# A change to a kernel

A Trainium2 kernel in Tile. Each change is traced through the code before it is run; then its result is given, and at the end why.

## The inputs

From the reference program:

~~~python
kernel_name = 'mk_decoder_postln_d1_seqx_r8_846ae0'
~~~

The reference program's inputs, by name, type and shape:

~~~text
x: float32 [64, 64, 256]
ctx_1024: float32 [64, 64, 128]
fside_BxSx2_0: float32 [64, 64, 2]
L0_attn_norm_w: float32 [256]
L0_attn_in_proj_w: float32 [6448, 256]
L0_attn_conv_w: float32 [3072, 4]
L0_attn_conv_b: float32 [3072]
L0_attn_dt_bias: float32 [48]
L0_attn_A_log: float32 [48]
L0_attn_D_param: float32 [48]
L0_attn_inner_norm_w: float32 [3072]
L0_attn_out_proj_w: float32 [256, 3072]
L0_attn_conv_state: float32 [1, 3072, 3]
L0_attn_ssm_state: float32 [1, 48, 128, 64]
L0_xattn_Wq: float32 [256, 256]
L0_xattn_Wkv: float32 [128, 512]
L0_xattn_Wout: float32 [256, 256]
L0_xattn_bout: float32 [256]
L0_ffn_wq_gate: int32 [704, 256]
L0_ffn_s_gate: float32 [704]
L0_ffn_wq_up: int32 [704, 256]
L0_ffn_s_up: float32 [704]
L0_ffn_wq_down: int32 [256, 704]
L0_ffn_s_down: float32 [256]
~~~

## The kernel

This version passes the check below. Parts that the changes do not touch are left out, as marked.

~~~python
import math
from contextlib import ExitStack
import concourse.bass as bass
import concourse.tile as tile
from concourse import mybir
from concourse.bass import ds, ts
# ... lines 7 to 17 stand in the diff
DI, NH, DH, DST, DCONV = 3072, 48, 64, 128, 4
NC = DI // P
TB = 512
# ... lines 21 to 27 stand in the diff
EPS = 1e-5
ZERO_POINT = 128.0
@with_exitstack
# ... lines 31 to 350 stand in the diff
    w = ctx.enter_context(tc.tile_pool(name="xa_w", bufs=1))
    NTT = T // P
    wq = w.tile([P, 2, DIM], F32)
    nc.sync.dma_start(out=wq, in_=a["wq"].rearrange("(c p) n -> p c n", p=P))
    wkv = w.tile([P, 2 * DIM], F32)
    nc.sync.dma_start(out=wkv, in_=a["wkv"])
    pos = w.tile([P, NTT, 2], F32)
    nc.sync.dma_start(out=pos, in_=a["pos"].rearrange("(t p) d -> p t d", p=P))
    ctxT = w.tile([P, T], F32)
    for i in range(4):
        nc.scalar.dma_start(out=ctxT[:, ts(i, T // 4)], in_=a["ctxT"][:, ts(i, T // 4)])
    wo = w.tile([P, 2, DIM], F32)
    nc.sync.dma_start(out=wo, in_=a["wo"].rearrange("(c p) n -> p c n", p=P))
    bo = w.tile([P, DIM], F32)
    nc.sync.dma_start(out=bo, in_=a["bo"].to_broadcast([P, DIM]))
    blk16 = w.tile([P, 16], F32)
    nc.gpsimd.memset(blk16, 1.0)
    nc.gpsimd.affine_select(
        out=blk16, in_=blk16, compare_op=ALU.is_ge, fill=0.0, base=0,
        pattern=[[-HD, 16]], channel_multiplier=1,
    )
    nc.gpsimd.affine_select(
        out=blk16, in_=blk16, compare_op=ALU.is_ge, fill=0.0, base=HD - 1,
        pattern=[[HD, 16]], channel_multiplier=-1,
    )
    blk = w.tile([P, 4], F32)
    nc.vector.tensor_reduce(blk, blk16.rearrange("p (r j) -> p j r", j=4), AX.X, ALU.add)
    FREQ = (1.0, 10000.0 ** -0.5)
    ang = w.tile([P, 2, NTT, 2, 2], F32)
    for f in range(2):
        nc.vector.tensor_scalar(ang[:, 0, :, :, f], pos, FREQ[f], None, ALU.mult)
    ang_s = ang[:, 0].rearrange("p t a f -> p (t a f)")
    ang_c = ang[:, 1].rearrange("p t a f -> p (t a f)")
    nc.vector.tensor_scalar(ang_c, ang_s, math.pi / 2, None, ALU.add)
    turns = w.tile([P, 2 * NTT * 4], F32)
    ang_f = ang.rearrange("p s t a f -> p (s t a f)")
    MAGIC = 1.5 * 2.0**23
    HI = 6.28125
    LO = 2.0 * math.pi - HI
    nc.vector.tensor_scalar(turns, ang_f, 1.0 / (2.0 * math.pi), MAGIC, ALU.mult, ALU.add)
    nc.vector.tensor_scalar(turns, turns, MAGIC, None, ALU.subtract)
    nc.vector.scalar_tensor_tensor(ang_f, turns, -HI, ang_f, ALU.mult, ALU.add)
    nc.vector.scalar_tensor_tensor(ang_f, turns, -LO, ang_f, ALU.mult, ALU.add)
    PI_IN = 3.1415925
    nc.vector.tensor_scalar(ang_f, ang_f, PI_IN, -PI_IN, ALU.min, ALU.max)
    cos8 = w.tile([P, NTT * 4, 2], F32)
    sin8 = w.tile([P, NTT * 4, 2], F32)
    for i in range(2):
        nc.scalar.activation(cos8[:, :, i], ang_c, AF.Sin)
    nc.scalar.activation(sin8[:, :, 0], ang_s, AF.Sin, scale=-1.0)
    nc.scalar.activation(sin8[:, :, 1], ang_s, AF.Sin)
    vblk = []
    for i in range(2):
        vt = w.tile([P, 2, XH // 2, 2 * (HD + 1)], F32, tag=f"vblk{i}", name=f"vblk{i}")
        nc.gpsimd.memset(vt, 0.0)
        nc.gpsimd.memset(vt[0:64, :, :, HD : HD + 1], 1.0)
        nc.gpsimd.memset(vt[64:128, :, :, 2 * HD + 1 :], 1.0)
        vblk.append(vt)
    x2p = ctx.enter_context(tc.tile_pool(name="x2", bufs=NB))
    x2 = []
    with ExitStack() as st:
        kp = st.enter_context(tc.tile_pool(name="xa_k", bufs=2))
        p_l = st.enter_context(tc.tile_pool(name="p_l", bufs=2, space=PSUM))
        p_e = st.enter_context(tc.tile_pool(name="p_e", bufs=2, space=PSUM))
        p_m = st.enter_context(tc.tile_pool(name="p_m", bufs=2, space=PSUM))
        def m_tile(shape, name):
            return p_m.tile(shape, F32, tag="m", name=name)
        def stage_qkv(t):
            x = xres[t // NT][:, t % NT, :]
            tp = m_tile([P, 2, P], "x_tp")
            for c in range(2):
                nc.tensor.transpose(tp[:, c, :], x[:, ts(c, P)], ident)
            xT = kp.tile([P, 2, P], F32, tag="xT", name="xT")
            nc.scalar.copy(xT, tp)
            qk = m_tile([P, 2 * XH, HD], "qk")
            qk_f = qk.rearrange("p h d -> p (h d)")
            for c in range(2):
                nc.tensor.matmul(
                    out=qk_f[:, 0:DIM], lhsT=xT[:, c, :], rhs=wq[:, c, :],
                    start=c == 0, stop=c == 1,
                )
            nc.tensor.matmul(
                out=qk_f[:, DIM:], lhsT=ctxT[:, ts(t, P)], rhs=wkv[:, 0:DIM],
                start=True, stop=True,
            )
            cs = cos8.rearrange("p (t j) u -> p t (j u)", j=4)[:, t, None, :]
# ... lines 437 to 439 left out
            nc.vector.tensor_tensor(rot, qk, cs.to_broadcast([P, 2 * XH, HD]), ALU.mult)
            qk_p = qk.rearrange("p h (j u) -> p h j u", u=2)
            sw_p = swp.rearrange("p h (j u) -> p h j u", u=2)
            for i in range(2):
                nc.vector.tensor_tensor(
                    sw_p[:, :, :, i], qk_p[:, :, :, 1 - i],
                    sn[:, :, :, i].to_broadcast([P, 2 * XH, 4]), ALU.mult,
                )
            nc.gpsimd.tensor_tensor(rot, rot, swp, ALU.add)
            vp = m_tile([P, 2, XH // 2, HD], "vp")
            wv = wkv[:, DIM:].rearrange("p (u r d) -> p r u d", r=2, d=HD)
            for r in range(2):
                for b in range(2):
                    nc.tensor.matmul(
                        out=vp[r * S : (r + 1) * S, b],
                        lhsT=ctxT[:, ds(t * P + b * S, S)], rhs=wv[:, r],
# ... lines 456 to 458 left out
            for r in range(2):
                rows = slice(r * S, (r + 1) * S)
                nc.scalar.copy(vb[rows, :, :, ds(r * (HD + 1), HD)], vp[rows])
            tp = m_tile([P, 4, P], "qk_tp")
            rot_f = rot.rearrange("p h d -> p (h d)")
            for c in range(4):
                nc.tensor.transpose(tp[:, c, :], rot_f[:, ts(c, P)], ident)
            qT = kp.tile([P, 2, P], F32, tag="qT", name="qT")
            nc.scalar.copy(qT, tp[:, 0:2, :])
            kb = kp.tile([P, 4, 4, S], F32, tag="kb", name="kb")
            nc.vector.tensor_tensor(
                kb,
                tp[:, 2:4, :].rearrange("p g (b k) -> p (g b) k", k=S)[:, :, None, :]
                .to_broadcast([P, 4, 4, S]),
                blk[:, None, :, None].to_broadcast([P, 4, 4, S]),
                ALU.mult,
            )
            return qT, kb, vb
        def stage_soft(qT, kb):
            halves = []
            for hf in range(2):
                lg = p_l.tile([P, 2, 2, 4 * S], F32, tag="lg", name="lg")
                for g in range(2):
                    for b in range(2):
                        for rr in range(2):
                            r = 2 * hf + rr
                            rows = slice(32 * r, 32 * r + 32)
                            nc.tensor.matmul(
                                out=lg[b * S : (b + 1) * S, rr, g, :],
                                lhsT=qT[rows, g, ts(b, S)],
                                rhs=kb[rows, 2 * g + b].rearrange("p j k -> p (j k)"),
                                start=True, stop=True,
                            )
                lg_v = lg.rearrange("p r g (j k) -> p (r g j) k", k=S)
                mx = kp.tile([P, 16], F32, tag="mx", name="mx")
                nc.vector.tensor_reduce(mx, lg_v, AX.X, ALU.max)
                e = kp.tile([P, 16, S], F32, tag="e", name="e")
                nc.vector.tensor_tensor(
                    e, lg_v, mx[:, :, None].to_broadcast([P, 16, S]), ALU.subtract
                )
                nc.scalar.activation(e, e, AF.Exp, scale=float(HD) ** -0.5)
                halves.append(e)
            return halves
        def stage_av(t, halves, vb, r4):
            eT = kp.tile([P, 16, P], F32, tag="eT", name="eT")
            for hf in range(2):
                for q in range(2):
                    tp = p_e.tile([P, 4, P], F32, tag="e", name="e_tp")
                    for i in range(4):
                        nc.tensor.transpose(
                            tp[:, i, :],
                            halves[hf][:, ds(2 * (4 * q + i), 2), :].rearrange("p h k -> p (h k)"),
                            ident,
                        )
                    nc.scalar.copy(eT[:, ds(8 * hf + 4 * q, 4), :], tp)
            av = m_tile([P, XH, HD + 1], "av")
            av_u = av.rearrange("p (u r) d -> p u (r d)", r=2)
            for r in range(4):
                for g in range(2):
                    for j2 in range(2):
                        u = 8 * g + 2 * r + j2
                        for b in range(2):
                            nc.tensor.matmul(
                                out=av_u[b * S : (b + 1) * S, u, :],
                                lhsT=eT[:, 4 * r + 2 * g + j2, ts(b, S)],
# ... lines 524 to 526 left out
            nc.vector.reciprocal(rc, av[:, :, HD])
            at = kp.tile([P, XH, HD], F32, tag="at", name="at")
            nc.vector.tensor_tensor(
                at, av[:, :, 0:HD], rc[:, :, None].to_broadcast([P, XH, HD]), ALU.mult
            )
            at_f = at.rearrange("p h d -> p (h d)")
            tp = m_tile([P, 2, P], "at_tp")
            for c in range(2):
                nc.tensor.transpose(tp[:, c, :], at_f[:, ts(c, P)], ident)
            atT = kp.tile([P, 2, P], F32, tag="atT", name="atT")
            nc.scalar.copy(atT, tp)
            xb = kp.tile([P, DIM], F32, tag="xb", name="xb")
            nc.gpsimd.tensor_tensor(xb, xres[t // NT][:, t % NT, :], bo, ALU.add)
            ps = m_tile([P, DIM], "wo_ps")
            for c in range(2):
                nc.tensor.matmul(
                    out=ps, lhsT=atT[:, c, :], rhs=wo[:, c, :], start=c == 0, stop=c == 1
                )
            nc.vector.tensor_tensor(r4[:, t % NT, :], ps, xb, ALU.add)
        nxt = stage_qkv(0)
        for t in range(NTT):
            qT, kb, vb = nxt
            halves = stage_soft(qT, kb)
            if t + 1 < NTT:
                nxt = stage_qkv(t + 1)
            if t % NT == 0:
                r4 = kp.tile([P, NT, DIM], F32, tag="r4", name="r4")
            stage_av(t, halves, vb, r4)
            if t % NT == NT - 1:
                x2t = x2p.tile([P, NT, DIM], F32, tag="x2", name="x2t")
                layernorm(kp, r4, x2t)
                x2.append(x2t)
    fw = ctx.enter_context(tc.tile_pool(name="ff_w", bufs=1))
    f1 = ctx.enter_context(tc.tile_pool(name="ff_1", bufs=1))
    fk = ctx.enter_context(tc.tile_pool(name="ff_k", bufs=2))
    p_g = ctx.enter_context(tc.tile_pool(name="p_g", bufs=4, space=PSUM))
    p_t = ctx.enter_context(tc.tile_pool(name="p_t", bufs=2, space=PSUM))
    p_d = ctx.enter_context(tc.tile_pool(name="p_d", bufs=2, space=PSUM))
    def dequantize(wt, qt, sc, n):
        nc.vector.tensor_scalar(wt, qt, -ZERO_POINT, None, ALU.add)
        nc.vector.tensor_tensor(wt, wt, sc[:, None, :].to_broadcast([wt.shape[0], n, sc.shape[-1]]), ALU.mult)
    w_gu = []
    for name in ("gate", "up"):
# ... lines 570 to 572 left out
        nc.sync.dma_start(out=sc, in_=a[f"s_{name}"].to_broadcast([P, HID]))
        wt = fw.tile([P, 2, HID], F32, tag=f"w_{name}", name=f"w_{name}")
        dequantize(wt, qt, sc, 2)
        w_gu.append(wt)
    NF1 = HID // P
    REST = HID - NF1 * P
    qt = f1.tile([P, NF, DIM], I32, tag="q_down", name="q_down")
# ... lines 580 to 582 left out
    nc.sync.dma_start(out=qt[0:REST, NF1, :], in_=a["w_down"][NF1 * P :])
    sc = f1.tile([P, DIM], F32, tag="s_down", name="s_down")
    nc.sync.dma_start(out=sc, in_=a["s_down"].to_broadcast([P, DIM]))
    wd = fw.tile([P, NF, DIM], F32, tag="w_down", name="w_down")
    dequantize(wd[:, 0:NF1, :], qt[:, 0:NF1, :], sc, NF1)
    dequantize(wd[0:REST, NF1:, :], qt[0:REST, NF1:, :], sc[0:REST], 1)
    out_v = out.rearrange("(n t p) d -> n p t d", t=NT, p=P)
    def ff_up(s):
        xT = fk.tile([P, 2, TB], F32, tag="xT", name="xT")
        for c in range(2):
            tp = p_t.tile([P, NT, P], F32, tag="t", name="x_tp")
            for t in range(NT):
                nc.tensor.transpose(tp[:, t, :], x2[s][:, t, ts(c, P)], ident)
            nc.scalar.copy(xT[:, c, :], tp.rearrange("p t d -> p (t d)"))
        hT = fk.tile([P, NF, TB], F32, tag="hT", name="hT")
        for f in range(NF):
            n = P if f < NF1 else REST
            gu = []
            for wt in w_gu:
                ps = p_g.tile([P, TB], F32, tag="g", name="gu_ps")
                for c in range(2):
                    nc.tensor.matmul(
                        out=ps[0:n], lhsT=wt[:, c, ds(f * P, n)], rhs=xT[:, c, :],
                        start=c == 0, stop=c == 1,
                    )
                gu.append(ps)
            sg = fk.tile([P, TB], F32, tag="sg", name="sg")
            nc.scalar.activation(sg[0:n], gu[0][0:n], AF.Silu)
            nc.vector.tensor_tensor(hT[0:n, f, :], sg[0:n], gu[1][0:n], ALU.mult)
        return hT
    def ff_down(s, hT):
        r = fk.tile([P, NT, DIM], F32, tag="r", name="r")
        for t in range(NT):
            ps = p_d.tile([P, DIM], F32, tag="d", name="d_ps")
            for f in range(NF):
                n = P if f < NF1 else REST
                nc.tensor.matmul(
                    out=ps, lhsT=hT[0:n, f, ts(t, P)], rhs=wd[0:n, f, :],
                    start=f == 0, stop=f == NF - 1,
                )
            nc.vector.tensor_tensor(r[:, t, :], ps, x2[s][:, t, :], ALU.add)
        o = fk.tile([P, NT, DIM], F32, tag="o", name="o")
        layernorm(fk, r, o)
        nc.sync.dma_start(out=out_v[s], in_=o)
    hT = ff_up(0)
    for s in range(NB):
        cur = hT
        if s + 1 < NB:
            hT = ff_up(s + 1)
        ff_down(s, cur)
def kernel(**inputs):
    import numpy as _np
    import concourse.bacc as _bacc
    from concourse.bass_utils import run_bass_kernel_spmd as _run
    i = {k: _np.asarray(v) for k, v in inputs.items()}
    def at(name):
# ... lines 639 to 659 stand in the diff
        "bo": i["L0_xattn_bout"].reshape(1, DIM),
        "w_gate": i["L0_ffn_wq_gate"].T,
        "s_gate": i["L0_ffn_s_gate"].reshape(1, HID),
        "w_up": i["L0_ffn_wq_up"].T,
        "s_up": i["L0_ffn_s_up"].reshape(1, HID),
        "w_down": i["L0_ffn_wq_down"].T,
        "s_down": i["L0_ffn_s_down"].reshape(1, DIM),
    }
    nc = _bacc.Bacc("TRN2", target_bir_lowering=False, num_devices=1)
    arrays, args = {}, {}
    for name, v in laid.items():
        v = _np.ascontiguousarray(v)
        arrays[f"in_{name}"] = v
        args[name] = nc.dram_tensor(
            f"in_{name}", v.shape, mybir.dt.from_np(v.dtype), kind="ExternalInput"
        ).ap()
    o = nc.dram_tensor("out_x", (T, DIM), F32, kind="ExternalOutput").ap()
    with tile.TileContext(nc) as tc:
        decoder_kernel(tc, args, o)
    r = _run(nc, [arrays], core_ids=[0])
    return r.results[0]["out_x"].reshape(B, S, DIM)
~~~

## The check

Each version is built for the chip and then run in the instruction-level simulator with its race detector on. The run must end, and the outputs must be finite and agree with the reference within bounds. A version can fail by a data race, a semaphore race, a deadlock, NaN or inf, wrong values, a read of memory that it has not written, or a refusal by the build. The simulator fills memory that was never written with NaN and refuses most reads of bytes that still belong to an earlier tile. Tile gives a tile its slot at its first write; tiles of one tag take their slots in the order in which the code first writes them, while other ready work may be reordered; a deadlock over slots is found when the kernel is built.

## Change 1, to the kernel above

~~~diff
--- before.py
+++ after.py
@@ -7,11 +7,13 @@
 from concourse.masks import make_identity
 from concourse._compat import with_exitstack
 F32 = mybir.dt.float32
+FR = mybir.dt.float32r
 I32 = mybir.dt.int32
 AF = mybir.ActivationFunctionType
 ALU = mybir.AluOpType
 AX = mybir.AxisListType
 PSUM = bass.MemoryType.PSUM
+DRAM = bass.MemoryType.DRAM
 P = 128
 B, S, DIM = 64, 64, 256
 T = B * S
@@ -21,7 +23,6 @@
 NB = T // TB
 NT = TB // P
 NSQ = TB // S
-GRP = 3
 XH, HD = 32, 8
 HID = 704
 NF = 6
@@ -31,320 +32,480 @@
 def decoder_kernel(ctx: ExitStack, tc: tile.TileContext, a: dict, out: bass.AP):
     nc = tc.nc
     const = ctx.enter_context(tc.tile_pool(name="const", bufs=1))
+    dram = ctx.enter_context(tc.tile_pool(name="x1_dram", bufs=1, space=DRAM))
     ident = const.tile([P, P], F32)
     make_identity(nc, ident)
     eps = const.tile([P, 1], F32)
     nc.gpsimd.memset(eps, EPS)
     ones = const.tile([P, 1], F32)
     nc.gpsimd.memset(ones, 1.0)
-    cum_m = const.tile([P, P], F32)
-    nc.gpsimd.memset(cum_m, 1.0)
-    nc.gpsimd.affine_select(
-        out=cum_m, in_=cum_m, compare_op=ALU.is_ge, fill=0.0, base=0,
-        pattern=[[1, P]], channel_multiplier=-1,
-    )
-    nc.gpsimd.memset(cum_m[0:64, 64:128], 0.0)
-    seg_m = const.tile([P, P], F32)
-    nc.gpsimd.memset(seg_m, 1.0)
-    nc.gpsimd.affine_select(
-        out=seg_m, in_=seg_m, compare_op=ALU.is_gt, fill=0.0, base=0,
-        pattern=[[-1, P]], channel_multiplier=1,
-    )
-    nc.gpsimd.memset(seg_m[64:128, 0:64], 0.0)
-    tri = const.tile([P, S], F32)
-    nc.gpsimd.tensor_copy(tri[0:64, :], cum_m[0:64, 0:64])
-    nc.gpsimd.tensor_copy(tri[64:128, :], cum_m[64:128, 64:128])
-    xpool = ctx.enter_context(tc.tile_pool(name="xres", bufs=NB))
-    x_v = a["x"].rearrange("(n t p) d -> n p t d", t=NT, p=P)
-    xres = []
-    for s in range(NB):
-        xt = xpool.tile([P, NT, DIM], F32, tag="xres", name=f"xres{s}")
-        xres.append(xt)
-    nc.sync.dma_start(out=xres[0], in_=x_v[0])
+    x1 = [dram.tile([P, NT, DIM], F32, tag=f"x1_{s}", name=f"x1_{s}") for s in range(NB)]
+    def rsqrt(pool, v, scale, shape, tag):
+        r = pool.tile(shape, F32, tag=tag, name=tag)
+        nc.scalar.activation(r, v, AF.Ln, bias=eps, scale=scale)
+        nc.scalar.activation(r, r, AF.Exp, scale=-0.5)
+        return r
     def layernorm(pool, r, dst):
         st = pool.tile([P, NT, 6], F32, tag="ln_st", name="ln_st")
         mv = pool.tile([P, NT, 2], F32, tag="ln_mv", name="ln_mv")
         for t in range(NT):
             nc.vector.bn_stats(st[:, t, :], r[:, t, :])
             nc.vector.bn_aggr(mv[:, t, :], st[:, t, :])
-        sd = pool.tile([P, NT], F32, tag="ln_sd", name="ln_sd")
-        nc.scalar.activation(sd, mv[:, :, 1], AF.Sqrt, bias=eps)
-        rs = pool.tile([P, NT], F32, tag="ln_rs", name="ln_rs")
-        nc.vector.reciprocal(rs, sd)
+        rs = rsqrt(pool, mv[:, :, 1], 1.0, [P, NT], "ln_rs")
         for t in range(NT):
             nc.vector.tensor_scalar(
                 dst[:, t, :], r[:, t, :], mv[:, t, 0:1], rs[:, t : t + 1],
                 ALU.subtract, ALU.mult,
             )
-    ssm_phase(tc, a, xres, x_v, const, ident, eps, ones, cum_m, seg_m, tri, layernorm)
+    ssm_phase(tc, a, x1, ident, ones, rsqrt, layernorm)
+    xpool = ctx.enter_context(tc.tile_pool(name="xres", bufs=1))
+    xres = []
+    for s in range(NB):
+        xt = xpool.tile([P, NT, DIM], F32, tag=f"xres{s}", name=f"xres{s}")
+        nc.sync.dma_start(out=xt, in_=x1[s])
+        xres.append(xt)
     xattn_ffn_phase(tc, a, xres, out, ident, layernorm)
 @with_exitstack
-def ssm_phase(ctx, tc, a, xres, x_v, const, ident, eps, ones, cum_m, seg_m, tri, layernorm):
+def ssm_phase(ctx, tc, a, x1, ident, ones, rsqrt, layernorm):
     nc = tc.nc
+    V, G, A = nc.vector, nc.gpsimd, nc.scalar
     w = ctx.enter_context(tc.tile_pool(name="ssm_w", bufs=1))
-    def load(name, shape, eng=nc.sync, src=None):
-        t = w.tile(shape, F32, tag=name, name=name)
-        eng.dma_start(out=t, in_=a[name] if src is None else src)
-        return t
-    w_in = a["w_in"].rearrange("(c p) n -> p c n", p=P)
-    norm_w = load("norm_w", [P, 2], nc.scalar)
-    w_bcd = load("w_bcd", [P, 2, 2 * DST + NH], nc.scalar, w_in[:, :, ds(2 * DI, 2 * DST + NH)])
-    dt_b = load("dt_b", [P, NH], nc.scalar, a["dt_b"].to_broadcast([P, NH]))
-    a_log = load("a_log", [P, NH], nc.scalar, a["a_log"].to_broadcast([P, NH]))
-    conv_w = load("conv_w", [P, NC, DCONV], nc.scalar)
-    conv_b = load("conv_b", [P, NC], nc.scalar)
-    conv_s = load("conv_s", [P, NC, DCONV - 1], nc.scalar)
-    d_par = load("d_par", [P, NC], nc.scalar)
-    in_w = load("in_w", [P, NC], nc.scalar)
-    WG = 4
-    CW = DI // WG
-    w_x, w_z = [], []
-    for g in range(WG):
-        w_x.append(load(f"w_x{g}", [P, 2, CW], nc.sync, w_in[:, :, ds(DI + g * CW, CW)]))
-        w_z.append(load(f"w_z{g}", [P, 2, CW], nc.scalar, w_in[:, :, ds(g * CW, CW)]))
-        if g == 0:
-            h0 = load("h0", [P, DI], nc.sync)
-            w_o = load("w_o", [P, NC, DIM], nc.scalar, a["w_o"].rearrange("(c p) d -> p c d", p=P))
-    for s in range(1, NB):
-        nc.sync.dma_start(out=xres[s], in_=x_v[s])
-    for c in range(NC):
-        nc.gpsimd.tensor_scalar(w_o[:, c, :], w_o[:, c, :], in_w[:, c : c + 1], None, ALU.mult)
-    exp_a = w.tile([P, NH], F32)
-    nc.scalar.activation(exp_a, a_log, AF.Exp)
+    wd = ctx.enter_context(tc.tile_pool(name="ssm_wd", bufs=1, space=DRAM))
+    sd_ = ctx.enter_context(tc.tile_pool(name="ssm_sd", bufs=2, space=DRAM))
     sp = ctx.enter_context(tc.tile_pool(name="ssm_s", bufs=2))
-    ap_ = ctx.enter_context(tc.tile_pool(name="ssm_a", bufs=2 * GRP))
-    wk = ctx.enter_context(tc.tile_pool(name="ssm_k", bufs=2))
     fp = ctx.enter_context(tc.tile_pool(name="ssm_f", bufs=1))
-    p_mm = ctx.enter_context(tc.tile_pool(name="p_mm", bufs=3, space=PSUM))
-    p_tr = ctx.enter_context(tc.tile_pool(name="p_tr", bufs=1, space=PSUM))
+    k2 = ctx.enter_context(tc.tile_pool(name="ssm_k2", bufs=2))
+    k3 = ctx.enter_context(tc.tile_pool(name="ssm_k3", bufs=3))
+    k4 = ctx.enter_context(tc.tile_pool(name="ssm_k4", bufs=4))
+    p_mm = ctx.enter_context(tc.tile_pool(name="p_mm", bufs=4, space=PSUM))
     p_y = ctx.enter_context(tc.tile_pool(name="p_y", bufs=1, space=PSUM))
     p_o = ctx.enter_context(tc.tile_pool(name="p_o", bufs=1, space=PSUM))
+    x_v = a["x"].rearrange("(n t p) d -> n p t d", t=NT, p=P)
+    xblk = {}
+    def load_x(s):
+        xblk[s] = sp.tile([P, NT, DIM], F32, tag="x", name="x")
+        nc.sync.dma_start(out=xblk[s], in_=x_v[s])
+    load_x(0)
+    def load(name, shape, bcast=False):
+        t = w.tile(shape, F32, tag=name, name=name)
+        nc.sync.dma_start(out=t, in_=a[name].to_broadcast(shape) if bcast else a[name])
+        return t
+    norm_w = load("norm_w", [P, 2])
+    w_bc = load("w_bc", [P, 2, 2 * DST])
+    w_dt = load("w_dt", [P, 2, NH])
+    dt_b = load("dt_b", [P, NH], True)
+    a_log = load("a_log", [P, NH], True)
+    conv_w = load("conv_w", [P, NC, DCONV])
+    conv_b = load("conv_b", [P, NC])
+    conv_s = load("conv_s", [P, NC, DCONV - 1])
+    d_par = load("d_par", [P, NC, 2, 1], True)
+    in_w = load("in_w", [P, NC])
+    cum_m = w.tile([P, P], F32)
+    G.memset(cum_m, 1.0)
+    G.affine_select(
+        out=cum_m, in_=cum_m, compare_op=ALU.is_ge, fill=0.0, base=0,
+        pattern=[[1, P]], channel_multiplier=-1,
+    )
+    G.memset(cum_m[0:64, 64:128], 0.0)
+    tri = w.tile([P, S], F32)
+    G.tensor_copy(tri[0:64, :], cum_m[0:64, 0:64])
+    G.tensor_copy(tri[64:128, :], cum_m[64:128, 64:128])
+    skip = w.tile([P, NC, 2, S], F32)
+    for b in range(2):
+        rows = slice(b * S, (b + 1) * S)
+        G.tensor_tensor(
+            skip[rows], d_par[rows].to_broadcast([S, NC, 2, S]),
+            ident[rows, None, None, rows].to_broadcast([S, NC, 2, S]), ALU.mult,
+        )
+    def split(hi, lo, v, hi_eng=None):
+        if hi_eng is A:
+            A.copy(hi, v)
+        else:
+            V.tensor_copy(hi, v)
+        V.tensor_tensor(lo, v, hi, ALU.subtract)
+    bc_h = w.tile([P, 2, 2 * DST], FR)
+    bc_l = w.tile([P, 2, 2 * DST], FR)
+    split(bc_h, bc_l, w_bc)
+    exp_a = w.tile([P, NH], F32)
+    A.activation(exp_a, a_log, AF.Exp)
+    G.tensor_scalar(conv_w, conv_w, 0.5, None, ALU.mult)
+    G.tensor_scalar(conv_b, conv_b, 0.5, None, ALU.mult)
+    G.tensor_scalar(in_w, in_w, 0.5, None, ALU.mult)
+    bnd = w.tile([P, NC, DCONV - 1], F32)
+    G.memset(bnd, 0.0)
+    tb = w.tile([P, NC, DCONV - 1], F32)
+    for k in range(DCONV - 1):
+        n = DCONV - 1 - k
+        G.tensor_tensor(
+            tb[:, :, 0:n], conv_s[:, :, k:], conv_w[:, :, k : k + 1].to_broadcast([P, NC, n]),
+            ALU.mult,
+        )
+        G.tensor_tensor(bnd[:, :, 0:n], bnd[:, :, 0:n], tb[:, :, 0:n], ALU.add)
+    WS = 2 * P + DIM + P
+    w_xh = [w.tile([P, 2, P], FR, tag=f"xh{c}", name=f"xh{c}") for c in range(NC)]
+    w_xl = [w.tile([P, 2, P], FR, tag=f"xl{c}", name=f"xl{c}") for c in range(NC)]
+    w_st = [wd.tile([P, 2, WS], F32, tag=f"ws{c}", name=f"ws{c}") for c in range(NC)]
+    raws, streams = {}, {}
+    def load_w(k):
+        s, c = divmod(k, NC)
+        if s == 0:
+            raws[c] = k2.tile([P, 2 * P + WS], F32, tag="raw", name="raw")
+            nc.sync.dma_start(out=raws[c], in_=a["w_pack"][c])
+        else:
+            streams[k] = k3.tile([P, 2, WS], FR, tag="ws", name="ws")
+            nc.sync.dma_start(out=streams[k].bitcast(F32), in_=w_st[c])
+    def prep_w(c):
+        raw = raws.pop(c)
+        wo = raw[:, 4 * P : 4 * P + DIM]
+        G.tensor_scalar(wo, wo, in_w[:, c : c + 1], None, ALU.mult)
+        split(w_xh[c].rearrange("p c n -> p (c n)"), w_xl[c].rearrange("p c n -> p (c n)"),
+              raw[:, 0 : 2 * P], A)
+        ws = k3.tile([P, 2, WS], FR, tag="ws", name="ws")
+        split(ws[:, 0, :], ws[:, 1, :], raw[:, 2 * P :], A)
+        nc.sync.dma_start(out=w_st[c], in_=ws.bitcast(F32))
+        streams[c] = ws
     def mm_tile(shape, name):
         return p_mm.tile(shape, F32, tag="mm", name=name)
-    def tr_tile(shape, name):
-        return p_tr.tile(shape, F32, tag="tr", name=name)
-    def stage_s(s):
-        x = xres[s]
+    def mm3(out, lh, ll, rh, rl, start=True, stop=True):
+        nc.tensor.matmul(out=out, lhsT=lh, rhs=rh, start=start, stop=False)
+        nc.tensor.matmul(out=out, lhsT=lh, rhs=rl, start=False, stop=False)
+        nc.tensor.matmul(out=out, lhsT=ll, rhs=rh, start=False, stop=stop)
+    shared = {}
+    def s_norm(s):
+        x = xblk[s]
         ss = sp.tile([P, NT], F32, tag="ss", name="ss")
-        sq = wk.tile([P, TB], F32, tag="ysq", name="sq")
-        for t in range(NT):
-            nc.scalar.activation(sq[:, 0:DIM], x[:, t, :], AF.Square, accum_out=ss[:, t : t + 1])
-        sd = sp.tile([P, NT], F32, tag="sd", name="sd")
-        nc.scalar.activation(sd, ss, AF.Sqrt, bias=eps, scale=1.0 / DIM)
-        rs = sp.tile([P, NT], F32, tag="rs", name="rs")
-        nc.vector.reciprocal(rs, sd)
-        xn = fp.tile([P, NT, DIM], F32, tag="r", name="xn")
-        for t in range(NT):
-            nc.vector.tensor_scalar(xn[:, t, :], x[:, t, :], rs[:, t : t + 1], None, ALU.mult)
+        sq = k2.tile([P, TB], F32, tag="ysq", name="sq")
+        for t in range(NT):
+            A.activation(sq[:, 0:DIM], x[:, t, :], AF.Square, accum_out=ss[:, t : t + 1])
+        rs = rsqrt(sp, ss, 1.0 / DIM, [P, NT], "rs")
+        xn = fp.tile([P, NT, DIM], F32, tag="xn", name="xn")
+        for t in range(NT):
+            V.tensor_scalar(xn[:, t, :], x[:, t, :], rs[:, t : t + 1], None, ALU.mult)
+        shared[s] = dict(xn=xn)
+    def s_tr(s):
+        xn = shared[s]["xn"]
         xnT = fp.tile([P, 2, TB], F32, tag="xnT", name="xnT")
+        xh = sp.tile([P, 2, TB], FR, tag="xh", name="xh")
+        xl = sp.tile([P, 2, TB], FR, tag="xl", name="xl")
         for cc in range(2):
-            tp = tr_tile([P, NT, P], "xn_tp")
+            tp = mm_tile([P, NT, P], "xn_tp")
             for t in range(NT):
                 nc.tensor.transpose(tp[:, t, :], xn[:, t, ts(cc, P)], ident)
-            nc.scalar.activation(
+            A.activation(
                 xnT[:, cc, :], tp.rearrange("p t d -> p (t d)"), AF.Copy,
                 scale=norm_w[:, cc : cc + 1],
             )
-        bc = []
-        for n in range(2):
-            ps = mm_tile([P, TB], "bc_ps")
+            split(xh[:, cc, :], xl[:, cc, :], xnT[:, cc, :])
+        shared[s].update(xnT=xnT, xh=xh, xl=xl)
+    def s_dt(s):
+        sh = shared[s]
+        ps = mm_tile([P, NT, NH], "dt_ps")
+        for t in range(NT):
             for cc in range(2):
                 nc.tensor.matmul(
-                    out=ps, lhsT=w_bcd[:, cc, ts(n, DST)], rhs=xnT[:, cc, :],
+                    out=ps[:, t, :], lhsT=sh["xnT"][:, cc, ts(t, P)], rhs=w_dt[:, cc, :],
                     start=cc == 0, stop=cc == 1,
                 )
-            sb = (fp, sp)[n].tile([P, TB], F32, tag=f"bc{n}", name=f"bc{n}")
-            nc.scalar.copy(sb, ps)
-            bc.append(sb)
-        bT, cT = bc
-        ps = mm_tile([P, NT, NH], "dt_ps")
-        for t in range(NT):
-            for cc in range(2):
-                nc.tensor.matmul(
-                    out=ps[:, t, :], lhsT=xnT[:, cc, ts(t, P)],
-                    rhs=w_bcd[:, cc, ds(2 * DST, NH)], start=cc == 0, stop=cc == 1,
-                )
         v = fp.tile([P, NT, NH], F32, tag="dt_v", name="dt_v")
-        nc.vector.tensor_tensor(v, ps, dt_b[:, None, :].to_broadcast([P, NT, NH]), ALU.add)
+        V.tensor_tensor(v, ps, dt_b[:, None, :].to_broadcast([P, NT, NH]), ALU.add)
         e = fp.tile([P, NT, NH], F32, tag="dt_e", name="dt_e")
-        nc.vector.tensor_scalar(e, v, -1.0, None, ALU.mult)
-        nc.vector.tensor_tensor(e, v, e, ALU.max)
-        nc.scalar.activation(e, e, AF.Exp, scale=-1.0)
-        nc.scalar.activation(e, e, AF.Ln, bias=ones)
-        nc.vector.scalar_tensor_tensor(e, v, 0.0, e, ALU.max, ALU.add)
-        dA = sp.tile([P, NT, NH], F32, tag="dA", name="dA")
-        nc.vector.scalar_tensor_tensor(
+        V.scalar_tensor_tensor(e, v, -1.0, v, ALU.mult, ALU.max)
+        A.activation(e, e, AF.Exp, scale=-1.0)
+        A.activation(e, e, AF.Ln, bias=ones)
+        V.scalar_tensor_tensor(e, v, 0.0, e, ALU.max, ALU.add)
+        dA = fp.tile([P, NT, NH], F32, tag="dA", name="dA")
+        V.scalar_tensor_tensor(
             dA, e, -1.0, exp_a[:, None, :].to_broadcast([P, NT, NH]), ALU.mult, ALU.mult
         )
+        sh["dA"] = dA
+    def s_bc(s, n):
+        sh = shared[s]
+        ps = mm_tile([P, TB], "bc_ps")
+        for cc in range(2):
+            cols = ts(n, DST)
+            mm3(ps, bc_h[:, cc, cols], bc_l[:, cc, cols], sh["xh"][:, cc, :], sh["xl"][:, cc, :],
+                cc == 0, cc == 1)
+        sb = fp.tile([P, TB], F32, tag=f"bc{n}", name=f"bc{n}")
+        A.copy(sb, ps)
+        if n == 0:
+            sh["bT"] = sb
+        else:
+            ch = sp.tile([P, TB], FR, tag="ch", name="ch")
+            cl = sp.tile([P, TB], FR, tag="cl", name="cl")
+            split(ch, cl, sb)
+            sh.update(cT=sb, ch=ch, cl=cl)
+    def s_cum(s):
+        sh = shared[s]
+        ps = mm_tile([P, NT, NH], "cum_ps")
+        nc.tensor.matmul(
+            out=ps.rearrange("p t h -> p (t h)"), lhsT=cum_m,
+            rhs=sh["dA"].rearrange("p t h -> p (t h)"), start=True, stop=True,
+        )
+        cum = sp.tile([P, NT, NH], F32, tag="cum", name="cum")
+        A.copy(cum, ps)
         ps = mm_tile([P, NT, S], "g_ps")
         for t in range(NT):
             for b in range(2):
                 cols = ds(t * P + b * S, S)
                 nc.tensor.matmul(
-                    out=ps[b * S : (b + 1) * S, t, :], lhsT=bT[:, cols], rhs=cT[:, cols],
-                    start=True, stop=True,
+                    out=ps[b * S : (b + 1) * S, t, :], lhsT=sh["bT"][:, cols],
+                    rhs=sh["cT"][:, cols], start=True, stop=True,
                 )
         g = sp.tile([P, NT, S], F32, tag="g", name="g")
-        nc.vector.tensor_tensor(g, ps, tri[:, None, :].to_broadcast([P, NT, S]), ALU.mult)
-        ps = mm_tile([P, NT, P], "cum_ps")
-        for t in range(NT):
-            nc.tensor.matmul(out=ps[0:NH, t, :], lhsT=dA[:, t, :], rhs=cum_m, start=True, stop=True)
-        cumT = sp.tile([NH, TB], F32, tag="cumT", name="cumT")
-        nc.scalar.copy(cumT, ps[0:NH].rearrange("p t d -> p (t d)"))
-        return dict(xnT=xnT, cT=cT, dA=dA, g=g, cumT=cumT)
-    def in_proj(wt, c, xnT):
+        V.tensor_tensor(g, ps, tri[:, None, :].to_broadcast([P, NT, S]), ALU.mult)
+        sh.update(cum=cum, g=g)
+    def s_cumT(s):
+        sh = shared[s]
+        ps = mm_tile([P, NT, P], "cumT_ps")
+        for t in range(NT):
+            nc.tensor.transpose(ps[0:NH, t, :], sh["cum"][:, t, :], ident)
+        cumT = fp.tile([NH, NT, 2, S], F32, tag="cumT", name="cumT")
+        A.copy(cumT.rearrange("h t b i -> h t (b i)"), ps[0:NH])
+        eT = fp.tile([NH, TB], F32, tag="eT", name="eT")
+        A.activation(eT, cumT.rearrange("h t b i -> h (t b i)"), AF.Exp)
+        cd = sd_.tile([NC, 2, NT, 2, S], F32, tag="cd", name="cd")
+        ed = sd_.tile([2, NC, TB], F32, tag="ed", name="ed")
+        for h in range(2):
+            for b in range(2):
+                nc.sync.dma_start(
+                    out=cd[:, b, :, h, :], in_=cumT[h * NC : (h + 1) * NC, :, b, :]
+                )
+        nc.sync.dma_start(out=ed.rearrange("h c n -> (h c) n"), in_=eT)
+        sh.update(cd=cd, ed=ed)
+    tl = {}
+    def load_ce(k):
+        s, c = divmod(k, NC)
+        sh = shared[s]
+        ci = k3.tile([P, NT, 2, S], F32, tag="ci", name="ci")
+        nc.sync.dma_start(
+            out=ci.rearrange("p t h i -> p (t h i)"),
+            in_=sh["cd"][c].rearrange("b t h i -> b (t h i)")[:, None, :].to_broadcast([2, S, TB]),
+        )
+        e = k3.tile([P, TB], F32, tag="e", name="e")
+        nc.sync.dma_start(
+            out=e, in_=sh["ed"][:, c, :][:, None, :].to_broadcast([2, DH, TB])
+        )
+        tl[k] = dict(m=ci, y=e)
+    def decay(k):
+        s, c = divmod(k, NC)
+        sh, m = shared[s], tl[k]["m"]
+        cum = sh["cum"].rearrange("p t (h c) -> p t h c", h=2)[:, :, :, c]
+        G.tensor_tensor(m, cum[:, :, :, None].to_broadcast([P, NT, 2, S]), m, ALU.subtract)
+        gd = k2.tile([P, NT, 2, S], F32, tag="gd", name="gd")
+        G.tensor_tensor(
+            gd, sh["g"][:, :, None, :].to_broadcast([P, NT, 2, S]),
+            skip[:, c, None].to_broadcast([P, NT, 2, S]), ALU.add,
+        )
+        tl[k]["gd"] = gd
+    def decay2(k):
+        m = tl[k]["m"]
+        mf = m.rearrange("p t h i -> p (t h i)")
+        A.activation(mf, mf, AF.Relu)
+        A.activation(mf, mf, AF.Exp, scale=-1.0)
+    def decay3(k):
+        m = tl[k]["m"]
+        V.tensor_tensor(m, m, tl[k].pop("gd"), ALU.mult)
+    def in_proj(wh, wl, sh):
         ps = mm_tile([P, TB], "in_ps")
-        per = NC // WG
         for cc in range(2):
-            nc.tensor.matmul(
-                out=ps, lhsT=wt[c // per][:, cc, ts(c % per, P)], rhs=xnT[:, cc, :],
-                start=cc == 0, stop=cc == 1,
+            mm3(ps, wh(cc), wl(cc), sh["xh"][:, cc, :], sh["xl"][:, cc, :], cc == 0, cc == 1)
+        return ps
+    def x_mm(k):
+        s, c = divmod(k, NC)
+        tl[k]["xps"] = in_proj(lambda cc: w_xh[c][:, cc, :], lambda cc: w_xl[c][:, cc, :], shared[s])
+    def x_init(k):
+        c = k % NC
+        xs = k4.tile([P, NSQ, S], F32, tag="xs", name="xs")
+        tl[k]["xs"] = xs
+        A.activation(
+            xs.rearrange("p b i -> p (b i)"), tl[k]["xps"], AF.Identity,
+            bias=conv_b[:, c : c + 1], scale=conv_w[:, c, DCONV - 1 : DCONV],
+        )
+    def x_conv(k):
+        c = k % NC
+        xs = tl[k]["xs"]
+        ps = tl[k].pop("xps").rearrange("p (b i) -> p b i", i=S)
+        for d in range(1, DCONV):
+            V.scalar_tensor_tensor(
+                xs[:, :, d:], ps[:, :, 0 : S - d],
+                conv_w[:, c, DCONV - 1 - d : DCONV - d], xs[:, :, d:], ALU.mult, ALU.add,
             )
-        return ps
-    def stage_a(st, c):
-        ps = in_proj(w_x, c, st["xnT"])
-        xp = wk.tile([P, NSQ, S + DCONV - 1], F32, tag="xp", name="xp")
-        nc.gpsimd.tensor_copy(
-            xp[:, :, 0 : DCONV - 1],
-            conv_s[:, c, None, :].to_broadcast([P, NSQ, DCONV - 1]),
-        )
-        nc.scalar.copy(xp[:, :, DCONV - 1 :], ps.rearrange("p (b i) -> p b i", i=S))
-        xs = ap_.tile([P, TB], F32, tag="xs", name="xs")
-        acc = xs.rearrange("p (b i) -> p b i", i=S)
-        nc.vector.tensor_scalar(
-            acc, xp[:, :, 0:S], conv_w[:, c, 0:1], conv_b[:, c : c + 1], ALU.mult, ALU.add
-        )
-        for k in range(1, DCONV):
-            nc.vector.scalar_tensor_tensor(
-                acc, xp[:, :, k : k + S], conv_w[:, c, k : k + 1], acc, ALU.mult, ALU.add
-            )
-        nc.scalar.activation(xs, xs, AF.Silu)
-        ps = in_proj(w_z, c, st["xnT"])
-        sz = ap_.tile([P, TB], F32, tag="sz", name="sz")
-        nc.scalar.activation(sz, ps, AF.Silu)
-        return xs, sz
-    def stage_b1(st, c, xs):
-        r = wk.tile([P, NT, 2, S], F32, tag="r", name="r")
-        nc.gpsimd.tensor_tensor(
-            r,
-            tri[:, None, None, :].to_broadcast([P, NT, 2, S]),
-            st["dA"][:, :, 2 * c : 2 * c + 2, None].to_broadcast([P, NT, 2, S]),
-            ALU.mult,
-        )
-        seg = mm_tile([P, TB], "seg_ps")
-        nc.tensor.matmul(
-            out=seg, lhsT=seg_m, rhs=r.rearrange("p t h i -> p (t h i)"), start=True, stop=True
-        )
-        m = wk.tile([P, NT, 2, S], F32, tag="m", name="m")
-        nc.scalar.activation(m.rearrange("p t h i -> p (t h i)"), seg, AF.Exp)
-        nc.vector.tensor_tensor(
-            m, m, st["g"][:, :, None, :].to_broadcast([P, NT, 2, S]), ALU.mult
-        )
-        tp = tr_tile([P, NT, P], "x_tp")
-        for t in range(NT):
-            nc.tensor.transpose(tp[:, t, :], xs[:, ts(t, P)], ident)
-        xt = wk.tile([P, NT, P], F32, tag="xt", name="xt")
-        nc.scalar.copy(xt, tp)
-        return m, xt
-    def stage_b2(st, c, xs, sz, m, xt, o_ps, ysum):
+        n = DCONV - 1
+        G.tensor_tensor(
+            xs[:, :, 0:n], xs[:, :, 0:n], bnd[:, c, None, :].to_broadcast([P, NSQ, n]), ALU.add
+        )
+    def x_silu1(k):
+        t = k3.tile([P, TB], F32, tag="tanh", name="tanh")
+        A.activation(t, tl[k]["xs"].rearrange("p b i -> p (b i)"), AF.Tanh)
+        tl[k]["xt_"] = t
+    def x_silu2(k):
+        xs = tl[k]["xs"].rearrange("p b i -> p (b i)")
+        V.scalar_tensor_tensor(xs, tl[k].pop("xt_"), 1.0, xs, ALU.add, ALU.mult)
+    def z_mm(k):
+        ws = streams[k]
+        tl[k]["zps"] = in_proj(
+            lambda cc: ws[:, 0, ts(cc, P)], lambda cc: ws[:, 1, ts(cc, P)], shared[k // NC]
+        )
+    def z_silu1(k):
+        t = k3.tile([P, TB], F32, tag="tanh", name="tanh")
+        A.activation(t, tl[k]["zps"], AF.Tanh, scale=0.5)
+        tl[k]["zt_"] = t
+    def z_silu2(k):
+        sz = k2.tile([P, TB], F32, tag="sz", name="sz")
+        V.scalar_tensor_tensor(sz, tl[k].pop("zt_"), 1.0, tl[k].pop("zps"), ALU.add, ALU.mult)
+        tl[k]["sz"] = sz
+    def x_tr(k):
+        xs = tl[k].pop("xs").rearrange("p (t b) i -> p t (b i)", b=2)
+        tp = mm_tile([P, NT, P], "x_tp")
+        for t in range(NT):
+            nc.tensor.transpose(tp[:, t, :], xs[:, t, :], ident)
+        tl[k]["tp"] = tp
+    def x_trc(k):
+        xt = k2.tile([P, NT, P], F32, tag="xt", name="xt")
+        A.copy(xt, tl[k].pop("tp"))
+        tl[k]["xt"] = xt
+    def y_mm(k):
         y_ps = p_y.tile([P, 2, TB], F32, tag="y", name="y_ps")
-        for t in range(NT):
-            for h in range(2):
-                for b in range(2):
-                    rows = slice(b * S, (b + 1) * S)
+        m, xt = tl[k].pop("m"), tl[k].pop("xt")
+        for t in range(NT):
+            for b in range(2):
+                rows = slice(b * S, (b + 1) * S)
+                for h in range(2):
                     nc.tensor.matmul(
                         out=y_ps[h * DH : (h + 1) * DH, b, ts(t, S)],
                         lhsT=xt[rows, t, ts(h, DH)], rhs=m[rows, t, h, :],
                         start=True, stop=True,
                     )
-        sel = wk.tile([NH, 2, DH], F32, tag="sel", name="sel")
-        nc.gpsimd.tensor_copy(
-            sel, ident[0:NH, 2 * c : 2 * c + 2, None].to_broadcast([NH, 2, DH])
-        )
-        cu = mm_tile([P, TB], "cum_b")
-        nc.tensor.matmul(
-            out=cu, lhsT=sel.rearrange("h k d -> h (k d)"), rhs=st["cumT"],
-            start=True, stop=True,
-        )
-        y = wk.tile([P, TB], F32, tag="y", name="y")
-        nc.scalar.activation(y, cu, AF.Exp)
+        tl[k]["yps"] = y_ps
+    def off_mm(k):
+        sh, ws = shared[k // NC], streams[k]
         off = mm_tile([P, TB], "off_ps")
-        nc.tensor.matmul(out=off, lhsT=h0[:, ts(c, P)], rhs=st["cT"], start=True, stop=True)
-        nc.vector.tensor_tensor(y, y, off, ALU.mult)
+        cols = ds(2 * P + DIM, P)
+        mm3(off, ws[:, 0, cols], ws[:, 1, cols], sh["ch"], sh["cl"])
+        tl[k]["off"] = off
+    def y_sum(k):
+        y = tl[k]["y"]
+        V.tensor_tensor(y, y, tl[k].pop("off"), ALU.mult)
         y_v = y.rearrange("p (t b i) -> p b t i", b=2, i=S)
-        nc.vector.tensor_tensor(
-            y_v, y_v, y_ps[:, :, 0 : NT * S].rearrange("p b (t i) -> p b t i", i=S), ALU.add
-        )
-        nc.vector.scalar_tensor_tensor(y, xs, d_par[:, c : c + 1], y, ALU.mult, ALU.add)
+        V.tensor_tensor(
+            y_v, y_v, tl[k].pop("yps")[:, :, 0 : NT * S].rearrange("p b (t i) -> p b t i", i=S),
+            ALU.add,
+        )
+    def y_gate(k):
+        y, sz = tl[k]["y"], tl[k]["sz"]
+        G.tensor_tensor(sz, y, sz, ALU.mult)
+    ysums = {}
+    def y_sq(k):
+        s, c = divmod(k, NC)
+        y = tl[k].pop("y")
         if c == 0:
-            nc.scalar.activation(ysum, y, AF.Square)
+            ysums[s] = sp.tile([P, TB], F32, tag="ysum", name="ysum")
+            A.activation(ysums[s], y, AF.Square)
         else:
-            sq = wk.tile([P, TB], F32, tag="ysq", name="ysq")
-            nc.scalar.activation(sq, y, AF.Square)
-            nc.gpsimd.tensor_tensor(ysum, ysum, sq, ALU.add)
-        nc.gpsimd.tensor_tensor(sz, y, sz, ALU.mult)
-        for d in range(2):
-            nc.tensor.matmul(
-                out=o_ps[:, d, :], lhsT=w_o[:, c, ts(d, P)], rhs=sz,
-                start=c == 0, stop=c == NC - 1,
-            )
-    def stage_f(s, o_ps, ysum):
-        x = xres[s]
-        o_sb = fp.tile([P, 2, TB], F32, tag="o_sb", name="o_sb")
-        for d in range(2):
-            nc.scalar.copy(o_sb[:, d, :], o_ps[:, d, :])
+            sq = k2.tile([P, TB], F32, tag="ysq", name="ysq")
+            A.activation(sq, y, AF.Square)
+            G.tensor_tensor(ysums[s], ysums[s], sq, ALU.add)
+    def p_hi(k):
+        ph = k2.tile([P, TB], FR, tag="ph", name="ph")
+        A.copy(ph, tl[k]["sz"])
+        tl[k]["ph"] = ph
+    def p_lo(k):
+        pl = k2.tile([P, TB], FR, tag="pl", name="pl")
+        V.tensor_tensor(pl, tl[k].pop("sz"), tl[k]["ph"], ALU.subtract)
+        tl[k]["pl"] = pl
+    o_acc = {}
+    def out_mm(k):
+        s, c = divmod(k, NC)
+        if c == 0:
+            o_acc[s] = p_o.tile([P, NT, DIM], F32, tag="o", name="o_ps")
+        d, ws = tl.pop(k), streams.pop(k)
+        cols = ds(2 * P, DIM)
+        for t in range(NT):
+            mm3(o_acc[s][:, t, :], d["ph"][:, ts(t, P)], d["pl"][:, ts(t, P)],
+                ws[:, 0, cols], ws[:, 1, cols], c == 0 and t % 2 == 0, c == NC - 1 and t % 2 == 1)
+    def finish(s):
+        x = xblk.pop(s)
+        o = o_acc.pop(s)
+        r = fp.tile([P, NT, DIM], F32, tag="r", name="f_r")
+        for t2 in range(2):
+            A.copy(r[:, ts(t2, 2), :], o[:, ts(t2, 2), :])
         ss = mm_tile([P, NT], "ss_ps")
+        ysum = ysums.pop(s)
         for t in range(NT):
             nc.tensor.matmul(
                 out=ss[:, t : t + 1], lhsT=ysum[:, ts(t, P)], rhs=ones, start=True, stop=True
             )
-        sd = sp.tile([P, NT], F32, tag="f_sd", name="f_sd")
-        nc.scalar.activation(sd, ss, AF.Sqrt, bias=eps, scale=1.0 / DI)
-        rs = sp.tile([P, NT], F32, tag="f_rs", name="f_rs")
-        nc.vector.reciprocal(rs, sd)
-        r = fp.tile([P, NT, DIM], F32, tag="r", name="f_r")
-        for t2 in range(NT // 2):
-            ps = mm_tile([P, 2, DIM], "o_tp")
-            for u in range(2):
-                for d in range(2):
-                    nc.tensor.transpose(
-                        ps[:, u, ts(d, P)], o_sb[:, d, ts(2 * t2 + u, P)], ident
-                    )
-            for u in range(2):
-                t = 2 * t2 + u
-                nc.vector.scalar_tensor_tensor(
-                    r[:, t, :], ps[:, u, :], rs[:, t : t + 1], x[:, t, :], ALU.mult, ALU.add
-                )
-        nc.gpsimd.tensor_tensor(r, r, x, ALU.add)
-        layernorm(sp, r, x)
-    groups = [(s, g) for s in range(NB) for g in range(NC // GRP)]
-    shared, made, acc = {}, {}, {}
-    def run_a(i):
-        s, g = groups[i]
-        if g == 0:
-            shared[s] = stage_s(s)
-        for c in range(g * GRP, (g + 1) * GRP):
-            made[s, c] = stage_a(shared[s], c)
-    def run_b(i):
-        s, g = groups[i]
-        if g == 0:
-            o_ps = p_o.tile([P, 2, TB], F32, tag="o", name="o_ps")
-            ysum = sp.tile([P, TB], F32, tag="ysum", name="ysum")
-            acc[s] = o_ps, ysum
-        cs = list(range(g * GRP, (g + 1) * GRP))
-        nxt = stage_b1(shared[s], cs[0], made[s, cs[0]][0])
-        for n, c in enumerate(cs):
-            cur = nxt
-            if n + 1 < GRP:
-                nxt = stage_b1(shared[s], cs[n + 1], made[s, cs[n + 1]][0])
-            stage_b2(shared[s], c, *made.pop((s, c)), *cur, *acc[s])
-        if g == NC // GRP - 1:
-            stage_f(s, *acc.pop(s))
-    run_a(0)
-    for i in range(len(groups)):
-        if i + 1 < len(groups):
-            run_a(i + 1)
-        run_b(i)
+        rs = rsqrt(sp, ss, 1.0 / DI, [P, NT], "f_rs")
+        for t in range(NT):
+            V.scalar_tensor_tensor(
+                r[:, t, :], r[:, t, :], rs[:, t : t + 1], x[:, t, :], ALU.mult, ALU.add
+            )
+        G.tensor_tensor(r, r, x, ALU.add)
+        layernorm(sp, r, r)
+        nc.sync.dma_start(out=x1[s], in_=r)
+        shared.pop(s)
+    N = NB * NC
+    lead = 9
+    jobs = {}
+    def at(n, f, *args):
+        jobs.setdefault(n, []).append((f, args))
+    for s in range(NB):
+        n = s * NC - lead
+        if s:
+            at(n - 1, load_x, s)
+        at(n, s_norm, s)
+        at(n + 1, s_tr, s)
+        at(n + 2, s_dt, s)
+        at(n + 3, s_bc, s, 0)
+        at(n + 4, s_bc, s, 1)
+        at(n + 5, s_cum, s)
+        at(n + 5, s_cumT, s)
+        at((s + 1) * NC + 1, finish, s)
+    for k in range(N):
+        s = k // NC
+        at(k - 3, load_ce, k)
+        at(k - 4 if s == 0 else k - 2, load_w, k)
+        if s == 0:
+            at(k - 3, prep_w, k)
+    def ok(k):
+        return 0 <= k < N
+    for n in range(-lead - 1, N + 2):
+        for f, args in jobs.get(n, ()):
+            f(*args)
+        if ok(n - 1):
+            y_gate(n - 1)
+        if ok(n + 1):
+            decay(n + 1)
+        if ok(n + 2):
+            x_mm(n + 2)
+            x_init(n + 2)
+        if ok(n + 1):
+            decay2(n + 1)
+        if ok(n - 1):
+            p_hi(n - 1)
+        if ok(n + 1):
+            decay3(n + 1)
+            x_tr(n + 1)
+            x_trc(n + 1)
+        if ok(n + 2):
+            x_conv(n + 2)
+        if ok(n - 1):
+            p_lo(n - 1)
+        if ok(n):
+            z_mm(n)
+            z_silu1(n)
+        if ok(n + 2):
+            x_silu1(n + 2)
+            x_silu2(n + 2)
+        if ok(n - 1):
+            y_sq(n - 1)
+        if ok(n):
+            z_silu2(n)
+            y_mm(n)
+            off_mm(n)
+            y_sum(n)
+        if ok(n - 1):
+            out_mm(n - 1)
 @with_exitstack
 def xattn_ffn_phase(ctx, tc, a, xres, out, ident, layernorm):
     nc = tc.nc
@@ -639,21 +800,37 @@
         return i["L0_attn_" + name]
     def tiled(v):
         return v.reshape(-1, P).T
+    def by_parity(v):
+        return v.reshape(v.shape[:-1] + (NC, 2)).swapaxes(-1, -2).reshape(v.shape)
+    def tiles_of(v):
+        return v.reshape(2, P, NC, P).transpose(2, 1, 0, 3).reshape(NC, P, 2 * P)
+    w_in = at("in_proj_w").T
+    w_pack = _np.concatenate(
+        [
+            tiles_of(w_in[:, DI : 2 * DI]),
+            tiles_of(w_in[:, 0:DI]),
+            at("out_proj_w").T.reshape(NC, P, DIM),
+            at("ssm_state").reshape(NC, 2, DST, DH).transpose(0, 2, 1, 3).reshape(NC, DST, P),
+        ],
+        axis=2,
+    )
+    w_bc = w_in[:, 2 * DI : 2 * DI + 2 * DST]
+    w_dt = by_parity(w_in[:, 2 * DI + 2 * DST :])
     laid = {
         "x": i["x"].reshape(T, DIM),
         "ctxT": i["ctx_1024"].reshape(T, -1).T,
         "pos": i["fside_BxSx2_0"].reshape(T, 2),
         "norm_w": tiled(at("norm_w")),
-        "w_in": at("in_proj_w").T,
+        "w_pack": w_pack,
+        "w_bc": w_bc.reshape(2, P, 2 * DST).transpose(1, 0, 2),
+        "w_dt": w_dt.reshape(2, P, NH).transpose(1, 0, 2),
         "conv_w": at("conv_w").reshape(NC, P, DCONV).transpose(1, 0, 2),
         "conv_b": tiled(at("conv_b")),
         "conv_s": at("conv_state").reshape(NC, P, DCONV - 1).transpose(1, 0, 2),
-        "dt_b": at("dt_bias").reshape(1, NH),
-        "a_log": at("A_log").reshape(1, NH),
-        "d_par": tiled(_np.repeat(at("D_param"), DH)),
+        "dt_b": by_parity(at("dt_bias")).reshape(1, NH),
+        "a_log": by_parity(at("A_log")).reshape(1, NH),
+        "d_par": at("D_param").reshape(1, NC, 2, 1),
         "in_w": tiled(at("inner_norm_w")),
-        "w_o": at("out_proj_w").T,
-        "h0": at("ssm_state").reshape(NH, DST, DH).transpose(1, 0, 2).reshape(DST, DI),
         "wq": i["L0_xattn_Wq"],
         "wkv": i["L0_xattn_Wkv"],
         "wo": i["L0_xattn_Wout"],
~~~

### Trace

1. Hunks in order.
 - Names: FR, DRAM added; GRP removed.
 - Decoder: `seg_m` is gone and `cum_m` and `tri` move into the SSM phase. `x1` is eight DRAM tiles. `rsqrt` becomes Ln then Exp. `xres` is loaded after the SSM phase, one tag per s.
 - SSM: new pools k2, k3, k4, DRAM pools wd and sd_, PSUM p_mm 4, p_y 1, p_o 1. Weights are split into FR hi/lo, decay is computed from `cum`, SiLU goes through Tanh, and the output projection puts tokens on partitions. Work is issued by a job table.
 - Host: `w_pack`, `w_bc`, `w_dt`, and head order by parity.

2. PSUM space. "mm" tiles are at most 2 KiB, so 4 banks. `y_ps` [P,2,512] takes 2 and `o_ps` [P,4,256] takes 2. The total is 8 of 8, which fits.

3. SBUF space in the SSM phase, bytes per partition, small tiles padded to 32.
 - w: 70976, of which xh/xl take 49152 and skip 12288.
 - sp: 20480*2 = 40960.
 - fp: 22784.
 - k2: (3584+6*2048)*2 = 31744.
 - k3: (5120+3*2048)*3 = 33792.
 - k4: 8192.
 - const: 576.
 - Sum: 209024. The usable space is about 208 KiB (about 212,800), so about 3,800 remain. It fits, narrowly. These pools, `const` apart, close before `xres` opens.

4. Job order, NC=24, N=192, n from -10 to 193. For s=0, `s_norm` runs at -9, `s_tr` -8, `s_dt` -7, `s_bc` -6 and -5, `s_cum` and `s_cumT` -4. Then `load_w(0)` -4, `load_ce(0)` and `prep_w(0)` -3, `x_mm(0)` -2, `decay(0)` -1, `z_mm(0)` 0, `out_mm(0)` 1. Every dictionary entry exists before its use. For k=24, `load_w` is at 22, and `w_st[0]` was written at -3. Last trip: `out_mm(191)` at 192, `finish(7)` at 193, which the range includes.

5. Can the slots of "ws" (3) deadlock? `prep_w(k)` at k-3 wants the slot of k-3, whose last reader `out_mm(k-3)` comes at k-2, later in the code. The first write must be held back. Does `out_mm(k-3)` need anything behind ws(k)? Its operands come from ws(k-3), x, e and m of k-3. The PSUM tiles issued before it include xps(k-1) at k-3, which needs `w_xh[k-1]`. That needs raw(k-1), released from raw(k-3) by the write of ws(k-3), which needs `out_mm(k-6)`. The chain runs strictly backwards. z_mm(k) comes at n=k, after the release. No cycle, given that other ready work may pass.

6. Other rings. e(k) at k-3 wants e(k-3), last read by `y_sq(k-3)` at k-2; nothing of k-3 needs e(k). raw has two live, k and k+1. xs is live from k-2 to k-1 in four slots. sz, xt, ph, pl fit in two. "mm": xps, tp, zps and off each end inside their iteration. x(s+2) is loaded at 24s+38, after `finish(s)` at 24s+25. xh(s+2) at 24s+40 comes after z_mm of block s. `o_ps` of s+1 is first written at the end of trip 24(s+1)+1, after `finish(s)` in that trip.

7. Accumulation in `o_ps`. t=0,1 share one bank and t=2,3 the other. At c=0 only even t carries start; `first_mm` clears the whole bank by the Trainium skill's PSUM page, so odd t finds clear bits and overwrites. Later c never clears. Could t=1 go ahead of t=0? Both read the same ph, pl and ws and stand in code order on one engine; no operand makes t=1 ready first. In `s_dt` each t closes before the next start. `mm3` puts start on the first product only.

8. `y_mm` row tiles: b=0 reads rows 0-63 and writes bank 0, b=1 reads rows 64-127 and writes bank 1. Different row tiles never share a bank, as `y_ps[..., b, ts(t, S)]` shows.

9. Decay values. `cum_m` gives cum_i as the sum over l<=i inside 64. m becomes cum_j - cum_i, which is >=0 for j<=i as dA<=0; Relu then Exp(-) gives the decay, and j>i gives 1 times a masked 0. `skip` is D on the diagonal, where m is exp(0)=1, so the D term survives. The removed `seg_m` and `sel` have no remaining reader.

10. Head order. `by_parity` puts head 2c+h at h*24+c. `cd[:, b, :, h, :]` takes rows h*24.., `ed` views as (h c), and `cum` is split "(h c)". `d_par` stays (NC,2). All agree. ci partitions are (b,j) and e partitions (h,d), matching their uses.

11. Packing: 256+256+256+128 = 896 = raw width. wo at 512:768 is scaled before the split; in ws, z is 0:256, wo 256:512, h0 512:640, matching `ds(2 * P, DIM)` and `ds(2 * P + DIM, P)`.

12. SiLU: halved conv weights give u/2, and (tanh+1)*u/2 is SiLU. z gives twice SiLU, undone by the halved `in_w`. ysum uses y before gating, as before. Boundary: bnd[i] sums conv_s[i+k]*w[k] for i<3-k, with w already halved; the shifted adds cover the rest.

13. Legality. GpSimd ops read only SBUF. Each Vector op has at most one PSUM tensor: `y_sum` takes off and yps in two instructions. FR DMAs are bitcast to F32 on both ways, so there is no cast on an HWDGE queue, where it would be illegal. Would the build demand that ws for s>=1 be rounded by its writer? The bytes were rounded by `split`; the Trainium skill does not say more. The `ci` and `e` loads pair a [128,512] destination with a [2,64,512] source of equal count; the destination keeps partitions in dim 0. Whether the builder minds the ranks is not shown.

14. Precision: hi*hi + hi*lo + lo*hi drops only lo*lo. The Ln/Exp form costs up to hundreds of ulp in rsqrt, small against a tolerance check.

15. DRAM ordering: `w_st`, `cd`, `ed` and `x1` are pool tiles, so the later loads wait on the stores by tracked dependency. `r` has one slot and its store precedes the next `finish`.

16. Weighing: no certain fault was found. The riskiest new access is the early write of ws(k) over ws(k-3), closed by the last reader `out_mm(k-3)`, which depends on nothing of ws(k). What remains is refusal by the build over FR by DMA or the rank mismatch. The forecast is a pass.

Verdict before the run: it passes the check (chance of passing: 75 in 100).

### Result

The version passed the check.

## Why change 1 passed

A near version produced NaN or inf:

~~~text
NonfiniteError: dt.float32@ci_349_set:[[512, 128], [1, 512]]_acted has 147 nonfinite elements, 0.22430419921875%
~~~

From that version to this one:

~~~diff
--- before.py
+++ after.py
@@ -291,5 +291,5 @@
         sh, m = shared[s], tl[k]["m"]
         cum = sh["cum"].rearrange("p t (h c) -> p t h c", h=2)[:, :, :, c]
-        G.tensor_tensor(m, m, cum[:, :, :, None].to_broadcast([P, NT, 2, S]), ALU.subtract)
+        G.tensor_tensor(m, cum[:, :, :, None].to_broadcast([P, NT, 2, S]), m, ALU.subtract)
         gd = k2.tile([P, NT, 2, S], F32, tag="gd", name="gd")
         G.tensor_tensor(
@@ -301,8 +301,9 @@
         m = tl[k]["m"]
         mf = m.rearrange("p t h i -> p (t h i)")
-        A.activation(mf, mf, AF.Exp)
+        A.activation(mf, mf, AF.Relu)
+        A.activation(mf, mf, AF.Exp, scale=-1.0)
     def decay3(k):
         m = tl[k]["m"]
-        V.scalar_tensor_tensor(m, m, 1.0, tl[k].pop("gd"), ALU.min, ALU.mult)
+        V.tensor_tensor(m, m, tl[k].pop("gd"), ALU.mult)
     def in_proj(wh, wl, sh):
         ps = mm_tile([P, TB], "in_ps")
@@ -422,5 +423,5 @@
         for t in range(NT):
             mm3(o_acc[s][:, t, :], d["ph"][:, ts(t, P)], d["pl"][:, ts(t, P)],
-                ws[:, 0, cols], ws[:, 1, cols], c == 0 and t % 2 == 0, c == NC - 1)
+                ws[:, 0, cols], ws[:, 1, cols], c == 0 and t % 2 == 0, c == NC - 1 and t % 2 == 1)
     def finish(s):
         x = xblk.pop(s)
~~~

The easiest place to break was the decay exponent above the diagonal. `m` holds every pair of j and i in a 64-token segment, and `g` masks j>i only later. `cum` falls with the token because `dA` is never positive. The near version formed cum_i - cum_j, which is positive for j>i, and applied `A.activation(mf, mf, AF.Exp)` before `ALU.min` with 1.0. A large gap overflows fp32 there. The message fits: it names `ci`, the tile behind `m`, with `_acted`, and 147 of 128*512 = 65536 elements is 0.2243%. The later `ALU.min` would cap an inf at 1, but the check refuses inf on the way.

The passing version forms cum_j - cum_i, clamps with `A.activation(mf, mf, AF.Relu)`, then takes `AF.Exp` with `scale=-1.0`. The exponent is never above 0, so the result is at most 1. For j<=i the clamp changes nothing beyond rounding; for j>i it gives 1, which the zeros of `tri` in `g` and of `skip` remove. The rule comes from the code's arithmetic and the message: clamp before the exponential.

The trace in hindsight. The forecast was right. Step 9 decided the numerics: it has the right sign, the Relu before the Exp, and "j>i gives 1 times a masked 0". It treats this as a matter of value and never asks whether the exponential can overflow, so the real risk is closed only implicitly. Step 16 ranks the `ws` ring as riskiest instead. The sums of step 3 recount to 209024 bytes with about 3,800 left, and the trips of steps 4 to 6 agree with the job table. Step 13 left open the FR tiles filled by a bitcast DMA and the rank mismatch of the `ci` and `e` loads; the pass settles both for the build and simulator. Their behaviour on a chip is not run.

To carry over. When a masked decay is rebuilt as the exponential of a difference of cumulative sums, check the sign of the exponent on the masked side too, and that the clamp stands before the exponential, since this check refuses an intermediate inf that a later minimum would hide.
